# A change to a kernel

A Trainium2 kernel in Tile for eight cores. Each change is traced through the code before it is run; then its result is given, and at the end why.

## The inputs

From the reference program:

~~~python
kernel_name = 'mk_sandwich_d2_jaxref_r8_121982'
~~~

The reference program's inputs, by name, type and shape, before any split over the cores:

~~~text
L0_attn_X: bfloat16 [2, 1024, 128]
L0_attn_W_qkv: bfloat16 [128, 3072]
L0_attn_W_out: bfloat16 [1024, 128]
L0_ffn_norm_weight: bfloat16 [128]
L0_ffn_router_w: bfloat16 [8, 128]
L0_ffn_sw1: bfloat16 [128, 512]
L0_ffn_sb1: bfloat16 [512]
L0_ffn_sw2: bfloat16 [512, 128]
L0_ffn_sb2: bfloat16 [128]
L0_ffn_ew1: bfloat16 [8, 128, 512]
L0_ffn_eb1: bfloat16 [8, 512]
L0_ffn_ew2: bfloat16 [8, 512, 128]
L0_ffn_eb2: bfloat16 [8, 128]
L1_attn_Wq: bfloat16 [2048, 128]
L1_attn_Wk: bfloat16 [2048, 128]
L1_attn_Wv: bfloat16 [2048, 128]
L1_attn_Wo: bfloat16 [128, 2048]
L1_attn_lambda_q1: bfloat16 [8, 128]
L1_attn_lambda_k1: bfloat16 [8, 128]
L1_attn_lambda_q2: bfloat16 [8, 128]
L1_attn_lambda_k2: bfloat16 [8, 128]
L1_attn_rms_scale: bfloat16 [256]
L1_ffn_w1_w: bfloat16 [512, 128]
L1_ffn_w1_s: bfloat16 [512]
L1_ffn_w2_w: bfloat16 [512, 128]
L1_ffn_w2_s: bfloat16 [512]
L1_ffn_h1_w: bfloat16 [512, 512]
L1_ffn_h1_s: bfloat16 [512]
L1_ffn_h2_w: bfloat16 [512, 512]
L1_ffn_h2_s: bfloat16 [512]
L1_ffn_w3_w: bfloat16 [128, 512]
L1_ffn_w3_s: bfloat16 [128]
~~~

## The kernel

This version passes the check below. Parts that the changes do not touch are left out, as marked.

~~~python
import math
import concourse.bass as bass
from concourse import mybir
from concourse.masks import make_identity
AF = mybir.ActivationFunctionType
ALU = mybir.AluOpType
AX = mybir.AxisListType.X
ENG = mybir.EngineType
BF, F16, F32, I32, U32 = (
    mybir.dt.bfloat16,
    mybir.dt.float16,
    mybir.dt.float32,
    mybir.dt.int32,
    mybir.dt.uint32,
)
LAMBDA_INIT = 0.8 - 0.6 * math.exp(-0.3)
GROUPS = [list(range(8))]
SC0 = 0.125
SC1 = 1.0 / math.sqrt(128.0)
ACT_SET = (1, 4, 7)
L0_LIMIT = 68.0
L1_LIMIT = 78.0
F16_LIMIT = 3.0e7
def input_shard_spec():
    every = ("core_a", "core_b", "hbm")
    spec = {
        "L0_attn_W_qkv": (None, every),
        "L0_attn_W_out": (every, None),
        "L1_attn_Wo": (None, every),
    }
    for n in ("Wq", "Wk", "Wv", "lambda_q1", "lambda_k1", "lambda_q2", "lambda_k2"):
        spec["L1_attn_" + n] = (every, None)
    return spec
class Clock:
    def __init__(self):
        self.t = {"P": 0.0, "A": 0.0, "D": 0.0, "G": 0.0}
        self.w, self.r, self.by = {}, {}, {}
        self.mark = 0.0
        self.rate = 1.95
    def cost(self, e, name, out, ins, kw):
        n = out.free_size()
        wide = out.dtype == F32 or any(str(i.space).endswith("PSUM") for i in ins)
        if e == "P":
            l = kw.get("lhsT", ins[0])
            if l.dtype == F32:
                return 4.1 * n / self.rate + 60
            if l.shape[0] == 64:
                return 186.0
            return n / self.rate + (11 if n == 65 else 2)
        if e == "A":
            return 60 + 0.83 * n
        if e == "G":
            return 500.0 if n <= 64 else 150 + 1.1 * n
        n = max([n] + [i.free_size() for i in ins if not i.dtype == BF])
        return 70 + (1.05 if wide else 0.55) * n + 60 * sum(1 for i in ins if i.free_size() == 1)
    def see(self, e, name, a, kw):
        aps = [v for v in a if isinstance(v, bass.AP)]
        out = kw.get("out")
        if out is None:
            if not aps:
                return
            out, aps = aps[0], aps[1:]
        ins = aps + [v for k, v in kw.items() if isinstance(v, bass.AP) and k not in ("out", "accum_out")]
        outs = [out] + ([kw["accum_out"]] if kw.get("accum_out") is not None else [])
        t = self.t[e]
        for i in ins:
            t = max(t, self.w.get(i.name, 0.0) + LAG.get((self.by.get(i.name), e), 100))
        for o in outs:
            t = max(t, self.r.get(o.name, 0.0))
            if self.by.get(o.name) != e:
                t = max(t, self.w.get(o.name, 0.0))
        end = t + self.cost(e, name, out, ins, kw)
        self.t[e] = end
        lat = 120 if e == "P" else 0
        for i in ins:
            self.r[i.name] = max(self.r.get(i.name, 0.0), end)
        for o in outs:
            self.w[o.name] = max(self.w.get(o.name, 0.0), end + lat)
            self.by[o.name] = e
        self.mark = max(self.mark, end + lat)
class Engine:
    def __init__(self, clock, key, eng):
        self.c, self.k, self.e = clock, key, eng
    def __getattr__(self, name):
        f = getattr(self.e, name)
        def call(*a, **kw):
            r = f(*a, **kw)
            self.c.see(self.k, name, a, kw)
            return r
        return call
class Stream:
    def __init__(self, gen, prio, low=False):
        self.gen, self.prio, self.low, self.gate = gen, prio, low, 0.0
LAG = {("D", "D"): 125, ("D", "G"): 150, ("D", "P"): 130, ("D", "A"): 130, ("P", "P"): 0, ("A", "A"): 0, ("G", "G"): 0}
POLL = "poll"
GO = "go"
def kernel(tc, ins, outs):
    nc = tc.nc
    ck = Clock()
    V, S, G, T = Engine(ck, "D", nc.vector), Engine(ck, "A", nc.scalar), Engine(ck, "G", nc.gpsimd), Engine(ck, "P", nc.tensor)
    out = outs[0]
    with (
        tc.tile_pool(name="cst", bufs=1) as cst,
        tc.tile_pool(name="ps", bufs=1, space=bass.MemoryType.PSUM) as ps,
    ):
        cur = {}
        bank = {}
        def free_at(tag):
            n = bank.get(tag, [None])[0]
            return max(ck.w.get(n, 0.0), ck.r.get(n, 0.0))
        def ptile(tag, shape, dt=F32):
            n = 2 if tag == "S" else 1
            t = ps.tile(shape, dt, name="ps" + tag, tag=tag, bufs=n)
            q = bank.setdefault(tag, [])
            if len(q) == n:
                ck.r[t[:].name] = free_at(tag)
                q.pop(0)
            q.append(t[:].name)
            return t
        def wk(shape, dt, name, **kw):
            return cur["wk"].tile(shape, dt, name=name, **kw)
        def st(shape, dt, name, **kw):
            return cur["st"].tile(shape, dt, name=name, **kw)
        x = [cst.tile([128, 8, 128], BF, name="x%d" % b) for b in range(2)]
# ... lines 125 to 127 left out
        W = cst.tile([128, 384], BF, name="W")
        nc.scalar.dma_start(out=W[:], in_=ins["L0_attn_W_qkv"][:, :])
        Wo0 = cst.tile([128, 128], BF, name="Wo0")
# ... lines 131 to 133 left out
        rows = cst.tile([128, 128], BF, name="rows")
        G.memset(rows[:], 0.0)
        wq1 = cst.tile([128, 2, 128], BF, name="wq1")
        wk1 = cst.tile([128, 2, 128], BF, name="wk1")
        wv1 = cst.tile([128, 2, 128], BF, name="wv1")
        wo1 = cst.tile([128, 256], BF, name="wo1")
        def col(n):
            return ins[n].rearrange("(c p) -> c p", p=128)
# ... lines 142 to 163 left out
        ew1 = cst.tile([128, 9, 512], BF, name="ew1")
        ew2 = cst.tile([128, 9, 4, 128], BF, name="ew2")
        b2 = cst.tile([9, 128], BF, name="b2")
        w1n = cst.tile([128, 4, 128], BF, name="w1n")
        w2n = cst.tile([128, 4, 128], BF, name="w2n")
        h1n = cst.tile([128, 4, 512], BF, name="h1n")
        h2n = cst.tile([128, 4, 512], BF, name="h2n")
        w3n = cst.tile([128, 512], BF, name="w3n")
# ... lines 172 to 180 left out
        nc.sync.dma_start(out=h2n[:], in_=ins["L1_ffn_h2_w"].rearrange("(c p) f -> p c f", p=128))
        nc.sync.dma_start(out=w3n[:], in_=ins["L1_ffn_w3_w"][:, :])
        id32 = cst.tile([128, 128], F32, name="id32")
        make_identity(nc, id32[:])
        ones32 = cst.tile([128, 128], F32, name="ones32")
        G.memset(ones32[:], 1.0)
        bd = cst.tile([128, 128], F32, name="bd")
# ... lines 188 to 190 left out
        mhalf = cst.tile([128, 8], F32, name="mhalf")
        G.memset(mhalf[:], -0.5)
        onesb = cst.tile([128, 1], BF, name="onesb")
        G.memset(onesb[:], 1.0)
        iota = cst.tile([128, 8], F32, name="iota")
        for e in range(8):
            G.memset(iota[:, e : e + 1], float(e))
        cbt = [cst.tile([128, 9], F32, name="cbt%d" % r) for r in range(2)]
        for r in range(2):
            G.memset(cbt[r][:, 8:9], 1.0)
        idb = cst.tile([128, 128], BF, name="idb")
        idh = cst.tile([128, 128], F16, name="idh")
# ... lines 203 to 205 left out
        vec = cst.tile([128, 68], F32, name="vec")
        vecb = cst.tile([128, 36], BF, name="vecb")
        nb1 = cst.tile([128, 36], F32, name="nb1")
        gam = cst.tile([128, 1], F32, name="gam")
        gF = cst.tile([128, 1], F32, name="gF")
        cbias = cst.tile([9, 128], F32, name="cbias")
        fi = cst.tile([1, 1], I32, name="fi")
        w1T = cst.tile([128, 512], BF, name="w1T")
        w2T = cst.tile([128, 512], BF, name="w2T")
        h1T = cst.tile([128, 4, 512], BF, name="h1T")
        h2T = cst.tile([128, 4, 512], BF, name="h2T")
        w3T = cst.tile([128, 4, 128], BF, name="w3T")
        held = {}
        side_tags = ["A", "B"]
        timed = [False]
        slots = [False]
        def now():
            return ck.t["P"]
        def acq(*tags):
            while True:
                free = [t for t in tags if not held.get(t) and (not timed[0] or free_at(t) <= now() + 150)]
                if free:
                    t = min(free, key=free_at)
                    held[t] = True
                    return t
                yield POLL
        def rel(t):
            held[t] = False
        def run(g):
            while True:
                try:
                    next(g)
                except StopIteration as e:
                    return e.value
        side = []
        def add(gen, prio, low=False):
            side.append(Stream(gen, prio, low))
            side.sort(key=lambda x: x.prio)
        def pump(lo=-1, hi=99):
            for x in list(side):
# ... lines 246 to 254 left out
                if y is None:
                    x.gate = ck.mark
                elif y is POLL or y is GO:
                    x.gate = 0.0
                    if ck.mark == 0.0 and y is POLL:
                        continue
                else:
                    x.gate = ck.w.get(y[:].name, 0.0)
                return True
            return False
        def wait_for(cond):
            n = 0
            while not cond():
                if not pump():
                    ck.t["P"] += 50
                    n += 1
                    assert n < 20000, [(x.gen.gi_code.co_name, x.gate, now()) for x in side]
        def fill(end, slack, urgent=900):
            first = True
            while first or now() + 300 < end + slack:
                if pump():
                    first = False
                elif now() + 50 < end:
                    ck.t["P"] += 50
                else:
                    break
            while now() + 300 < end + urgent and pump(0, 1.5):
                pass
        def urgent(n, lo=0.0):
            for _ in range(n):
                if not pump(lo, 0.75):
                    break
        def evac(dst, src):
            if timed[0] and not slots[0] and ck.t["A"] < ck.t["D"] + 100:
                S.copy(dst, src)
            else:
                V.tensor_copy(dst, src)
        def exchange(dst, src, pattern, kind):
            with tc.collective(replica_groups=GROUPS, shared_outs=[dst[:]], sems=1) as cc:
                (recv,) = cc.sems
                inc = cc.remote_dma_broadcast_einops(dst[:], src, remote_sem=recv, **{kind: pattern})
                cc.wait_inc(recv, inc, acquire=[dst[:]])
            ck.t["G"] = max(ck.t["G"], ck.w.get(src.name, 0.0)) + 300
            ck.w[dst[:].name] = ck.t["G"] + 3300
        def network(safe):
            D0 = F32 if safe else F16
            D1 = F32 if safe else BF
            sfx = "s" if safe else "f"
            NW = 514 if safe else 520
            def guard():
# ... lines 305 to 320 left out
                m = wk([128, 128], F32, "gm", bufs=1)
                S.copy(m[:], pm[:, 0, :])
                f2 = wk([128, 2], F32, "f2")
                V.tensor_scalar(out=f2[:], in0=pf[:], scalar1=1e17, scalar2=1.0, op0=ALU.min, op1=ALU.max)
# ... lines 325 to 351 left out
            def alloc0(b):
                t = "s" if safe else "%d" % b
                hT[b] = st([128, 8, 128], D0, "hT", tag="hT" + t)
                KT[b] = st([128, 8, 128], D0, "KT", tag="KT" + t)
                QT[b] = st([128, 8, 128], D0, "QT", tag="QT" + t)
                Va[b] = st([128, 8, 2, 65], D0, "Va", tag="Va" + t)
                G.memset(Va[b][:, :, :, 64:65], 1.0)
            xc = [st([128, 128], F32, "xc", tag="xc%d" % b) for b in range(2)]
            mu = [st([128, 2], F32, "mu", tag="mu%d" % b) for b in range(2)]
            def scaled(o, i, g, eng):
                if safe:
                    V.tensor_copy(o, i)
                elif eng == "v":
                    V.tensor_scalar(out=o, in0=i, scalar1=g, scalar2=0.0, op0=ALU.mult, op1=ALU.add)
                else:
                    S.activation(o, i, AF.Copy, scale=g)
            def norm0(b, half, fast):
                sl = slice(4 * half, 4 * half + 4)
                cs = range(4 * half, 4 * half + 4)
                s6 = wk([128, 4, 6], F32, "s6")
                rs = wk([128, 4], F32, "rs0", bufs=2)
# ... lines 373 to 379 left out
                return rs
            def apply0(b, half, rs, act):
                h = wk([128, 4, 128], D0, "h0", tag="h0" + sfx, bufs=2)
                nm = wk([128, 4], F32, "nm0", bufs=2)
                sl = slice(4 * half, 4 * half + 4)
                if act:
                    V.scalar_tensor_tensor(out=nm[:], in0=mv0[b][:, sl, 0], scalar=-1.0, in1=rs[:], op0=ALU.mult, op1=ALU.mult)
                for i in range(4):
                    c = 4 * half + i
                    if act and i >= 2:
                        S.activation(h[:, i, :], x[b][:, c, :], AF.Identity, scale=rs[:, i : i + 1], bias=nm[:, i : i + 1])
                    else:
                        V.tensor_scalar(out=h[:, i, :], in0=x[b][:, c, :], scalar1=mv0[b][:, c, 0:1], scalar2=rs[:, i : i + 1], op0=ALU.subtract, op1=ALU.mult)
                return h
            def flip0(b, half, h, tag, eng):
                pt = ptile(tag, [128, 4, 128], D0)
                for i in range(4):
                    T.transpose(pt[:, i, :], h[:, i, :], ident[D0][:])
                o = hT[b][:, 4 * half : 4 * half + 4, :]
                if eng == "v":
                    V.tensor_copy(o, pt[:])
                else:
                    S.copy(o, pt[:])
            def proj(b, i, half, dst, g, tag, eng):
                pk = ptile(tag, [128, 4, 128])
                T.matmul(pk[:], lhsT=Wd[:, i:384:3], rhs=hT[b][:, 4 * half : 4 * half + 4, :], start=True, stop=True)
                scaled(dst[:, 4 * half : 4 * half + 4, :], pk[:], g, eng)
            def vproj(b, half, tag, eng):
                pk = ptile(tag, [128, 4, 128])
                for i in range(4):
                    T.matmul(pk[:, i, :], lhsT=hT[b][:, 4 * half + i, :], rhs=Wd[:, 2:384:3], start=True, stop=True)
                scaled(Va[b][:, 4 * half : 4 * half + 4, :, 0:64], pk[:].rearrange("p i (h d) -> p i h d", h=2), gF[:], eng)
            def own(b):
                V.tensor_copy(mu[b][:], mv0[b][:, bass.ds(pid, 1), :].rearrange("p a f -> p (a f)"))
                V.tensor_scalar(out=xc[b][:], in0=x[b][:, bass.ds(pid, 1), :].rearrange("p a f -> p (a f)"), scalar1=mu[b][:, 0:1], scalar2=0.0, op0=ALU.subtract, op1=ALU.add)
            def head(b):
                alloc0(b)
                gg = guard() if not safe else iter(())
                rs = [None, None]
                next(gg, None)
                rs[0] = norm0(b, 0, True)
                next(gg, None)
                rs[1] = norm0(b, 1, True)
                next(gg, None)
                h0 = apply0(b, 0, rs[0], not safe)
                next(gg, None)
                flip0(b, 0, h0, "A", "v")
                h1 = apply0(b, 1, rs[1], not safe)
                next(gg, None)
                proj(b, 1, 0, KT[b], gF[:], "O", "v")
                proj(b, 0, 0, QT[b], gam[:], "E", "s")
                flip0(b, 1, h1, "B", "v")
                proj(b, 1, 1, KT[b], gF[:], "A", "s")
                vproj(b, 0, "O", "v")
                vproj(b, 1, "E", "v")
            def head_late(b):
                alloc0(b)
                rs = [norm0(b, half, False) for half in range(2)]
                yield rs[0]
                for half in range(2):
                    h = apply0(b, half, rs[half], False)
                    yield
                    t = yield from acq(*side_tags)
                    flip0(b, half, h, t, "v")
                    rel(t)
                for half in range(2):
                    for i, dst, g in ((1, KT[b], gF), (0, QT[b], gam)):
                        yield hT[b]
                        t = yield from acq(*side_tags)
                        proj(b, i, half, dst, g[:], t, "v")
                        rel(t)
                    yield hT[b]
                    t = yield from acq(*side_tags)
                    vproj(b, half, t, "v")
                    rel(t)
                own(b)
            def safe_probs(score, scale):
                s = ptile("S", [128, 2, 512])
# ... lines 458 to 473 left out
            def send_tile(b):
                snd[b] = st([128, 8, 128], D0, "snd", tag="snds" if safe else "snd%d" % b)
            def normalize(Os):
                On = wk([128, 4, 128], D0, "On", tag="On" + sfx)
                rl = wk([128, 2, 4], F32, "rl0")
                for j in range(2):
                    V.reciprocal(rl[:, j, :], Os[j][:, :, 64])
                for j in range(2):
                    V.tensor_tensor(out=On[:, :, 64 * j : 64 * j + 64], in0=Os[j][:, :, 0:64], in1=rl[:, j, :].unsqueeze(2).to_broadcast([128, 4, 64]), op=ALU.mult)
                return On
            def post0(b, qh, On):
# ... lines 485 to 488 left out
                OT = wk([128, 4, 128], D0, "OT", tag="OT" + sfx)
# ... lines 490 to 503 left out
            def l0_safe(b):
                for qh in range(2):
                    Os = [ptile("OE"[j], [128, 4, 65]) for j in range(2)]
                    for j in range(2):
                        hs = slice(64 * j, 64 * j + 64)
                        for g in range(4):
                            pT = safe_probs(lambda s, n: T.matmul(s[:, n, :], lhsT=QT[b][hs, 4 * qh + g, :], rhs=KT[b][hs, 4 * n : 4 * n + 4, :], start=True, stop=True), SC0)
                            for c in range(8):
                                T.matmul(Os[j][:, g, :], lhsT=pT[:, c, :], rhs=Va[b][:, c, j, :], start=(c == 0), stop=(c == 7))
                    run(post0(b, qh, normalize(Os)))
            var = [None, None]
            def advance(b, o, eps, dt, name, into=None):
                def small(n, w=1):
                    return wk([128, w], F32, n, tag="%s%d" % (n, b), bufs=2)
# ... lines 518 to 564 left out
            def ffn0(b):
                yield rcv[b]
                while b and timed[0] and not free1[0]:
                    yield POLL
                t = yield from acq(*side_tags)
                pf = ptile(t, [128, 128])
# ... lines 571 to 585 left out
                cT = wk([9, 128], F32, "cT", tag="cT%d" % b, bufs=1)
                routed, turned = [False], [False]
                def router():
                    t = yield from acq(*side_tags)
# ... lines 590 to 617 left out
                    yield
                    t = yield from acq(*side_tags)
                    pc = ptile(t, [128, 128])
                    T.transpose(pc[0:9, :], cb[:], id32[:])
                    V.tensor_copy(cT[:], pc[0:9, :])
                    rel(t)
                    turned[0] = True
                if timed[0]:
                    add(router(), 0.45 + 0.2 * b)
                else:
                    yield from router()
                te = yield from acq("A", "B")
                eo = ptile(te, [128, 4, 128])
                hbs, acc = {}, [None]
                def ready_cb():
                    return turned[0] and (not timed[0] or "done" in cbdone)
                def w1(e):
                    t = yield from acq(*side_tags)
                    ph = ptile(t, [128, 4, 128])
                    for c in range(4):
                        T.matmul(ph[:, c, :], lhsT=ew1[:, e, c * 128 : (c + 1) * 128], rhs=nTb[:], start=True, stop=True)
                    hb = wk([128, 4, 128], BF, "hb", tag="hb%d" % (0 if not timed[0] else b), bufs=4)
                    if e in ACT_SET:
                        for c in range(4):
                            S.activation(hb[:, c, :], ph[:, c, :], AF.Relu, bias=vec[:, 4 * e + c : 4 * e + c + 1])
                    else:
                        V.tensor_tensor(out=hb[:], in0=ph[:], in1=nb1[:, 4 * e : 4 * e + 4].unsqueeze(2).to_broadcast([128, 4, 128]), op=ALU.max)
                    hbs[e] = hb
                    rel(t)
                def w2(e):
                    for c in range(4):
                        T.matmul(eo[:, e % 4, :], lhsT=hbs[e][:, c, :], rhs=ew2[:, e, c, :], start=(c == 0), stop=(c == 3 and e < 8))
                    if e == 8:
                        T.matmul(eo[:, 0, :], lhsT=cT[:], rhs=cbias[:], start=False, stop=True)
                def fold(e):
                    na = wk([128, 128], F32, "facc", tag="facc%d" % b, bufs=3)
                    if e == 0:
                        V.tensor_scalar(out=na[:], in0=eo[:, 0, :], scalar1=cb[:, 0:1], scalar2=0.0, op0=ALU.mult, op1=ALU.add)
                    else:
                        V.scalar_tensor_tensor(out=na[:], in0=eo[:, e % 4, :], scalar=cb[:, e : e + 1], in1=acc[0][:], op0=ALU.mult, op1=ALU.add)
                    acc[0] = na
                done = [0]
                def folds(n):
                    while routed[0] and done[0] < n:
                        fold(done[0])
                        done[0] += 1
                def out(e):
                    while done[0] <= e - 4:
                        folds(e - 3)
                        if done[0] <= e - 4:
                            yield POLL
                    yield hbs[e]
                    if e == 8:
                        while not ready_cb():
                            yield POLL
                    w2(e)
                    folds(e)
                for e in range(9):
                    yield from w1(e)
                    if e >= 2:
                        yield from out(e - 2)
                    else:
                        yield GO
                for e in (7, 8):
                    yield from out(e)
                yield
                folds(9)
                rel(te)
                h = advance(b, acc[0][:], 1e-5, D1, "h2", src1[b][:, 0:128])
                yield
                t = yield from acq(*side_tags)
                pt = ptile(t, [128, 128], D1)
                T.transpose(pt[:], h, ident[D1][:])
                V.tensor_copy(src1[b][:, 130:258], pt[:])
                rel(t)
                ag[b] = st([128, 8, 258], D1, "ag", tag="ags" if safe else "ag%d" % b)
                exchange(ag[b], src1[b][:], "R p f -> S p R f", "repeat")
                free1[0] = True
            Q1 = [[None] * 4, [None] * 4]
            cbdone = {}
            free1 = [False]
            prepped = [False]
            P = [{}, {}]
            com = {}
            def l1_q(b):
                for mq in range(4):
                    t = yield from acq(*side_tags)
                    pq = ptile(t, [128, 4, 128])
                    for i in range(4):
                        m = 4 * mq + i
                        T.matmul(pq[:, i, :], lhsT=com["t"][:, m // 2, (m % 2) * 128 : (m % 2) * 128 + 128], rhs=src1[b][:, 130:258], start=True, stop=True)
                    qt = st([128, 4, 128], D1, "q1", tag="q1%d%s" % (mq, "s" if safe else "%d" % b))
                    evac(qt[:], pq[:])
                    Q1[b][mq] = qt
                    rel(t)
            def l1_scores(i):
                b, o, c = i // 16, i // 8 % 2, i % 8
                s = ptile("S", [128, 2, 512])
                for j in range(2):
                    T.matmul(s[:, j, :], lhsT=ag[b][:, c, 130:258], rhs=Q1[b][2 * o + j][:], start=True, stop=True)
                return s
            def l1_exp(i, s):
                b, o, c = i // 16, i // 8 % 2, i % 8
                pt = cur["pp"].tile([128, 8, 128], BF, name="P", tag="P", bufs=20)
                S.activation(pt[:].rearrange("p a b -> p (a b)"), s[:].rearrange("p a b -> p (a b)"), AF.Exp, scale=SC1)
                P[b][o, c] = pt
            oacc = [None, None]
            def l1_values(b, o, done=None):
                Un = wk([128, 4, 128], D1, "Un", tag="Un" + sfx)
                for hh in range(4):
                    h = 4 * o + hh
                    tu = yield from (acq("O", "E") if slots[0] or safe else acq("O", "E", "A", "B"))
                    U = ptile(tu, [128, 2, 129])
                    for i in range(2):
                        if safe:
                            qm = Q1[b][h // 2][:, (2 * h + i) % 4, :]
                            pT = safe_probs(lambda s, n: [T.matmul(s[:, n, 128 * k : 128 * k + 128], lhsT=qm, rhs=ag[b][:, 4 * n + k, 130:258], start=True, stop=True) for k in range(4)], SC1)
                        for c in range(8):
                            l = pT[:, c, :] if safe else P[b][o, c][:, 2 * hh + i, :]
                            T.matmul(U[:, i, :], lhsT=l, rhs=ag[b][:, c, 0:129], start=(c == 0), stop=(c == 7))
                        if i == 0:
                            yield GO
                    rl = wk([128, 2], F32, "rl1")
                    V.reciprocal(rl[:], U[:, :, 128])
                    u2 = wk([128, 128], F32, "u2")
                    V.tensor_scalar(out=u2[:], in0=U[:, 1, 0:128], scalar1=rl[:, 1:2], scalar2=com["lam"][:, h : h + 1], op0=ALU.mult, op1=ALU.mult)
                    V.scalar_tensor_tensor(out=Un[:, hh, :], in0=U[:, 0, 0:128], scalar=rl[:, 0:1], in1=u2[:], op0=ALU.mult, op1=ALU.subtract)
                    rel(tu)
                    if hh % 2 and done is not None:
                        done(Un, hh // 2)
                    if hh < 3:
                        yield GO
                return Un
            def l1_project(b, o, Un, p):
                cm = com["t"]
                t = yield from acq(*side_tags)
                pt = ptile(t, [128, 2, 128], D1)
                for k in range(2):
                    T.transpose(pt[:, k, :], Un[:, 2 * p + k, :], ident[D1][:])
                UT = wk([128, 2, 128], D1, "UT", tag="UT" + sfx)
                V.tensor_copy(UT[:], pt[:])
                rel(t)
                yield
                t = yield from acq(*side_tags)
                pg = ptile(t, [128, 2, 256])
                for k in range(2):
                    T.matmul(pg[:, k, :], lhsT=UT[:, k, :], rhs=cm[:, 4 * o + 2 * p + k, 256:512], start=True, stop=True)
                ms = wk([128, 2], F32, "ms")
                tu = wk([128, 128], F32, "junk2", bufs=1)
                for k in range(2):
                    V.scalar_tensor_tensor(out=tu[:], in0=pg[:, k, 0:128], scalar=1.0 / 256.0, in1=Un[:, 2 * p + k, :], op0=ALU.mult, op1=ALU.mult, accum_out=ms[:, k : k + 1])
                me = wk([128, 2], F32, "me")
                V.tensor_scalar(out=me[:], in0=ms[:], scalar1=1e-5, scalar2=0.0, op0=ALU.add, op1=ALU.add)
                rr = wk([128, 2], F32, "rr")
                G.tensor_tensor(out=rr[:], in0=me[:], in1=mhalf[:, 0:2], op=ALU.pow)
                yield
                for k in range(2):
                    na = wk([128, 128], F32, "oacc%d" % b, tag="oacc%d" % b, bufs=2)
                    if oacc[b] is None:
                        V.tensor_scalar(out=na[:], in0=pg[:, k, 128:256], scalar1=rr[:, k : k + 1], scalar2=0.0, op0=ALU.mult, op1=ALU.add)
                    else:
                        V.scalar_tensor_tensor(out=na[:], in0=pg[:, k, 128:256], scalar=rr[:, k : k + 1], in1=oacc[b][:], op0=ALU.mult, op1=ALU.add)
                    oacc[b] = na
                rel(t)
            def ffn1_a(b):
                h3 = advance(b, oacc[b][:], 1e-5, BF, "h3")
                yield
                t = yield from acq(*side_tags)
                pt = ptile(t, [128, 128], BF)
                T.transpose(pt[:], h3, idb[:])
                h3T = wk([128, 128], BF, "h3T")
                V.tensor_copy(h3T[:], pt[:])
                rel(t)
                yield
                ta = yield from acq(*side_tags)
                pa = ptile(ta, [128, 4, 128])
                for c in range(4):
                    T.matmul(pa[:, c, :], lhsT=w1T[:, c * 128 : (c + 1) * 128], rhs=h3T[:], start=True, stop=True)
                tb = yield from acq(*side_tags)
                pc = ptile(tb, [128, 4, 128])
                for c in range(4):
                    T.matmul(pc[:, c, :], lhsT=w2T[:, c * 128 : (c + 1) * 128], rhs=h3T[:], start=True, stop=True)
                th = wk([128, 4, 128], F32, "th", bufs=1)
                S.activation(th[:], pa[:], AF.Tanh, scale=0.5)
                pm = wk([128, 4, 128], F32, "pm", bufs=1)
                V.tensor_scalar(out=pm[:], in0=pc[:], scalar1=0.5, scalar2=0.0, op0=ALU.mult, op1=ALU.add)
                V.tensor_tensor(out=pm[:], in0=pa[:], in1=pm[:], op=ALU.mult)
                rel(ta)
                rel(tb)
                yield
                hb = wk([128, 4, 128], BF, "hb1", tag="hb1%d" % b, bufs=1)
                for k in range(2):
                    V.scalar_tensor_tensor(out=hb[:, 2 * k : 2 * k + 2, :], in0=th[:, 2 * k : 2 * k + 2, :], scalar=1.0, in1=pm[:, 2 * k : 2 * k + 2, :], op0=ALU.add, op1=ALU.mult)
                return hb
            def ffn1_b(b, hb):
                for wT in (h1T, h2T):
                    t = yield from acq(*side_tags)
                    pa = ptile(t, [128, 4, 128])
                    nb = wk([128, 4, 128], BF, "hb2", tag="hb2%d" % b)
                    for ic in range(4):
                        for oc in range(4):
                            T.matmul(pa[:, oc, :], lhsT=wT[:, ic, oc * 128 : (oc + 1) * 128], rhs=hb[:, ic, :], start=(ic == 0 and oc == 0), stop=(ic == 3), skip_group_check=True)
                    for k in range(2):
                        S.activation(nb[:, 2 * k : 2 * k + 2, :], pa[:, 2 * k : 2 * k + 2, :], AF.Gelu)
                    hb = nb
                    rel(t)
                    yield
                t = yield from acq(*side_tags)
                po = ptile(t, [128, 128])
                for ic in range(4):
                    T.matmul(po[:], lhsT=hb[:, ic, :], rhs=w3T[:, ic, :], start=(ic == 0), stop=(ic == 3))
                x4 = advance(b, po[:], None, BF, "x4")
                rel(t)
                return x4
            def finish(b, x4):
                fin = wk([128, 8, 128], BF, "fin", tag="fin%d" % (0 if safe else b), bufs=1)
                exchange(fin, x4[:], "R p f -> S p R f", "repeat")
                nc.sync.dma_start(out=out[b].rearrange("(r p) f -> p r f", p=128), in_=fin[:])
# ... lines 836 to 889 left out
                    t = yield from acq(*side_tags)
                    pn = ptile(t, [128, 2, 128])
                    for m in range(2):
                        T.matmul(pn[:, m, :], lhsT=a[:, m, :], rhs=a[:, m, :], start=True, stop=True)
                    n1 = wk([128, 2, 128], BF, "N1", bufs=1)
                    V.tensor_copy(n1[:], pn[:])
                    rel(t)
                    yield
                    t = yield from acq(*side_tags)
                    pn2 = ptile(t, [128, 2, 128])
                    for m in range(2):
                        T.matmul(pn2[:, m, :], lhsT=n1[:, m, :], rhs=n1[:, m, :], start=True, stop=True)
                    n2 = wk([128, 2, 128], F32, "N2", bufs=1)
                    V.tensor_copy(n2[:], pn2[:])
                    rel(t)
                    rs = wk([128, 2], F32, "grs1")
                    n3 = wk([128, 128], F32, "N3", bufs=1)
                    for m in range(2):
                        V.scalar_tensor_tensor(out=n3[:], in0=n2[:, m, :], scalar=1.0, in1=n2[:, m, :], op0=ALU.mult, op1=ALU.mult, accum_out=rs[:, m : m + 1])
                    yield
                    t = yield from acq(*side_tags)
                    pt = ptile(t, [128, 2])
                    T.matmul(pt[:], lhsT=ones32[:], rhs=rs[:], start=True, stop=True)
                    g1 = wk([128, 2], F32, "g1")
                    lim = (L1_LIMIT / (128.0 * SC1)) ** 8
                    V.tensor_scalar(out=g1[:], in0=pt[:], scalar1=lim, scalar2=0.0, op0=ALU.is_lt, op1=ALU.add)
                    rel(t)
                    V.tensor_tensor(out=cs[:, 0:256].rearrange("p (a b) -> p a b", a=2), in0=a[:], in1=g1[:].unsqueeze(2).to_broadcast([128, 2, 128]), op=ALU.mult)
                    ok = wk([128, 1], F32, "ok")
                    V.tensor_tensor(out=ok[:], in0=gam[:], in1=g1[:, 0:1], op=ALU.mult)
                    V.tensor_tensor(out=tail[:, 1:2], in0=ok[:], in1=g1[:, 1:2], op=ALU.mult)
                    G.memset(cs[:, 516:520], 0.0)
                com["t"] = st([128, 8, NW], D1, "com")
                exchange(com["t"], cs[:], "R p f -> S p R f", "repeat")
                yield com["t"]
                lam = st([128, 8], F32, "lam")
                tails = com["t"][:, :, 512:514] if safe else com["t"][:, :, 512:516].bitcast(F32)
                V.tensor_copy(lam[:], tails[:, :, 0])
                com["lam"] = lam
                if not safe:
                    oks = wk([128, 8], F32, "oks")
                    V.tensor_copy(oks[:], tails[:, :, 1])
                    om = wk([128, 1], F32, "om")
                    V.tensor_reduce(out=om[:], in_=oks[:], axis=AX, op=ALU.min)
                    yield
                    t = yield from acq(*side_tags)
                    pt = ptile(t, [128, 2])
                    T.matmul(pt[0:1, 0:1], lhsT=om[:], rhs=ones32[:, 0:1], start=True, stop=True)
                    V.tensor_scalar(out=fi[:], in0=pt[0:1, 0:1], scalar1=127.5, scalar2=0.0, op0=ALU.is_lt, op1=ALU.add)
                    rel(t)
            def prep_vec():
                t = yield from acq(*side_tags)
                pv = ptile(t, [128, 128], BF)
                T.transpose(pv[:], rows[:], idb[:])
                V.tensor_copy(vec[:], pv[:, 0:68])
                V.tensor_copy(vecb[:], pv[:, 0:36])
                V.tensor_scalar(out=nb1[:], in0=vec[:, 0:36], scalar1=-1.0, scalar2=0.0, op0=ALU.mult, op1=ALU.add)
                rel(t)
                yield
            def prep_ffn0():
                z = wk([128, 36, 9], BF, "zb", bufs=1)
                G.memset(z[:], 0.0)
                es = [e for e in range(9) if e not in ACT_SET]
                for e in es:
                    G.tensor_copy(z[:, 4 * e : 4 * e + 4, e], vecb[:, 4 * e : 4 * e + 4])
                yield ew2
                t = yield from acq(*side_tags)
                pb = ptile(t, [128, 128])
                for e in es:
                    for c in range(4):
                        T.matmul(pb[0:9, :], lhsT=z[:, 4 * e + c, :], rhs=ew2[:, e, c, :], start=(e == es[0] and c == 0), stop=(e == es[-1] and c == 3))
                V.tensor_tensor(out=cbias[:], in0=pb[0:9, :], in1=b2[:], op=ALU.add)
                rel(t)
                cbdone["done"] = True
                return
                yield
            def prep_ffn1():
                dg = cur["st"].tile([128, 17, 128], BF, name="dg")
                for k in range(0, 17, 4):
                    yield
                    n = min(4, 17 - k)
                    V.tensor_tensor(out=dg[:, k : k + n, :], in0=idb[:].unsqueeze(1).to_broadcast([128, n, 128]), in1=vec[:, 45 + k : 45 + k + n].unsqueeze(2).to_broadcast([128, n, 128]), op=ALU.mult)
                yield w3n
                jobs = []
                for n, k0, dst in ((w1n, 0, w1T), (w2n, 4, w2T)):
                    jobs.append(([n[:, c, :] for c in range(4)], [k0 + c for c in range(4)], dst[:].rearrange("p (a b) -> p a b", a=4)))
                for n, k0, dst in ((h1n, 8, h1T), (h2n, 12, h2T)):
                    for oc in range(4):
                        jobs.append(([n[:, oc, 128 * c : 128 * c + 128] for c in range(4)], [k0 + oc] * 4, dst[:, :, oc * 128 : (oc + 1) * 128]))
                jobs.append(([w3n[:, 128 * c : 128 * c + 128] for c in range(4)], [16] * 4, w3T[:]))
                for blocks, ks, dst in jobs:
                    t = yield from acq(*side_tags)
                    pt = ptile(t, [128, 4, 128])
                    for c in range(4):
                        T.matmul(pt[:, c, :], lhsT=blocks[c], rhs=dg[:, ks[c], :], start=True, stop=True)
                    evac(dst, pt[:])
                    rel(t)
                    if dst is not jobs[-1][2]:
                        yield GO
                prepped[0] = True
            if safe:
                timed[0] = False
                side_tags[:] = ["A", "B", "E", "O"]
                for b in range(2):
                    run(head_late(b)) if b else (head(b), proj(b, 0, 1, QT[b], gam[:], "A", "v"), own(b))
                    l0_safe(b)
                    if b == 0:
                        run(prep_l1())
                    run(ffn0(b))
                    run(l1_q(b))
                    for o in range(2):
                        Un = run(l1_values(b, o))
                        for p in range(2):
                            run(l1_project(b, o, Un, p))
                    x4 = run(ffn1_b(b, run(ffn1_a(b))))
                    finish(b, x4)
                return
            timed[0] = True
            for t, at in ((x[0], 2.6), (W, 2.8), (Wo0, 2.9), (x[1], 3.5), (rows, 10), (wq1, 17), (wk1, 17.5), (wv1, 18), (wo1, 18.5), (ew2, 24), (b2, 25), (ew1, 27), (w1n, 28), (w2n, 28), (h1n, 28), (h2n, 28), (w3n, 28.5)):
                ck.w[t[:].name] = at * 1000.0
            def prep():
                yield rows
                yield from prep_vec()
                add(prep_ffn1(), 9, True)
                add(prep_l1(), 1.4)
            def tail_q0():
                t = yield from acq(*side_tags)
                proj(0, 0, 1, QT[0], gam[:], t, "v")
                rel(t)
                yield
                yield from head_late(1)
                ready1[0] = True
            ready1 = [False]
            def l0_scores(i):
                b, qh, c = i // 16, i // 8 % 2, i % 8
                s = ptile("S", [128, 2, 512])
                for j in range(2):
                    hs = slice(64 * j, 64 * j + 64)
                    T.matmul(s[:, j, :], lhsT=KT[b][hs, c, :], rhs=QT[b][hs, 4 * qh : 4 * qh + 4, :], start=True, stop=True)
                return s
            Os = [None]
            def l0_values(i):
                b, qh, c = i // 16, i // 8 % 2, i % 8
                if c == 0:
                    Os[0] = [ptile("OE"[j], [128, 4, 65]) for j in range(2)]
                for j in range(2):
                    for g in range(4):
                        T.matmul(Os[0][j][:, g, :], lhsT=P[0][i][:, j, g * 128 : (g + 1) * 128], rhs=Va[b][:, c, j, :], start=(c == 0 and g == 0), stop=(c == 7), skip_group_check=True)
                ck.t["P"] += 109
                if c == 7:
                    return normalize(Os[0])
            def post(i, On):
                b, qh = i // 16, i // 8 % 2
                yield On
                yield from post0(b, qh, On)
                if qh == 1:
                    add(ffn0(b), 0.5 + 0.2 * b)
            oct_done = [0]
            left = [4, 4]
            blocks = [0]
            tails = [0]
            def project(b, o, Un, p):
                yield Un
                yield from l1_project(b, o, Un, p)
                left[b] -= 1
            def values(b, o):
                yield from l1_values(b, o, lambda Un, p: add(project(b, o, Un, p), 1))
                oct_done[0] += 1
            def both(b):
                while left[b]:
                    yield POLL
                while b and not exps_done[0]:
                    yield POLL
                while not prepped[0]:
                    yield POLL
                hb = yield from ffn1_a(b)
                while not exps_done[0]:
                    yield POLL
                finish(b, (yield from ffn1_b(b, hb)))
            fins = [None, None]
            exps_done = [False]
            with tc.manual_schedule(engines={ENG.PE, ENG.Activation, ENG.DVE}):
                head(0)
                add(tail_q0(), 2)
                add(prep(), 3)
                own0 = [False]
                slots[0] = True
                ck.rate = 1.95
                ss = {0: l0_scores(0), 1: l0_scores(1)}
                for i in range(32):
                    if i == 0:
                        vnext = 0
                    pt = cur["pp"].tile([128, 2, 512], BF, name="P", tag="P", bufs=20)
                    S.activation(pt[:], ss.pop(i)[:], AF.Exp, scale=SC0)
                    print("EST0", i, ck.t["A"]-900)
                    P[0][i] = pt
                    end = ck.t["A"]
                    urgent(2)
                    while vnext < i and (vnext % 8 or vnext == 0 or vnext < i - 1):
                        On = l0_values(vnext)
                        if On is not None:
                            add(post(vnext, On), 0)
                        vnext += 1
                    if i == 5:
                        own(0)
                    if i == 14:
                        wait_for(lambda: ready1[0])
                    if i == 16:
                        add(prep_ffn0(), 8)
                    fill(end, 500)
                    if i + 2 < 32:
                        ss[i + 2] = l0_scores(i + 2)
                    urgent(3)
                On = l0_values(31)
                slots[0] = False
                ck.rate = 1.3
                add(post(31, On), 0)
                side_tags[:] = ["A", "O", "E", "B"]
                P[0].clear()
                wait_for(lambda: ag[0] is not None and com.get("lam") is not None)
                qd = [False, False]
                def queries(b):
                    yield from l1_q(b)
                    yield ag[b]
                    qd[b] = True
                add(queries(0), 0)
                wait_for(lambda: qd[0])
                slots[0] = True
                ck.rate = 1.95
                ss = {0: l1_scores(0), 1: l1_scores(1)}
                asked = False
                add(both(0), 0.8)
                add(both(1), 0.5)
                for i in range(32):
                    b, o, c = i // 16, i // 8 % 2, i % 8
                    if i == 6:
                        side_tags[:] = ["A", "B"]
                    if i >= 20:
                        wait_for(lambda: 8 * oct_done[0] > i - 20)
                    l1_exp(i, ss.pop(i))
                    print("EST1", i, ck.t["A"]-900)
                    end = ck.t["A"]
                    if c == 7:
                        add(values(b, o), 0)
                    if not asked and ag[1] is not None:
                        asked = True
                        add(queries(1), 0.6)
                    if i == 14:
                        while not qd[1]:
                            if not asked and ag[1] is not None:
                                asked = True
                                add(queries(1), 0.6)
                            wait_for(lambda: qd[1] or (not asked and ag[1] is not None))
                    urgent(2, 0.1)
                    pump(0, 0)
                    urgent(2, 0.1)
                    pump(0.76, 3.5)
                    fill(end, 200, 0)
                    if i + 2 < 32:
                        ss[i + 2] = l1_scores(i + 2)
                    urgent(2, 0.1)
                exps_done[0] = True
                slots[0] = False
                ck.rate = 1.3
                side_tags[:] = ["A", "O", "E", "B"]
                wait_for(lambda: not side)
        with (
            tc.tile_pool(name="fst", bufs=1) as cur["st"],
            tc.tile_pool(name="fwk", bufs=2) as cur["wk"],
            tc.tile_pool(name="fpp", bufs=1) as cur["pp"],
        ):
            network(False)
        held.clear()
        v = nc.values_load(fi[0:1, 0:1], min_val=0, max_val=1)
        with tc.If(v != 0):
            with (
                tc.tile_pool(name="sst", bufs=1) as cur["st"],
                tc.tile_pool(name="swk", bufs=1) as cur["wk"],
            ):
                network(True)
~~~

## The check

Each version is built for the chip and then run in the instruction-level simulator with its race detector on. The run must end, and the outputs must be finite and agree with the reference within bounds. A version can fail by a data race, a semaphore race, a deadlock, NaN or inf, wrong values, a read of memory that it has not written, or a refusal by the build. The simulator fills memory that was never written with NaN and refuses most reads of bytes that still belong to an earlier tile. Tile gives a tile its slot at its first write; tiles of one tag take their slots in the order in which the code first writes them, while other ready work may be reordered; a deadlock over slots is found when the kernel is built.

## Change 1, to the kernel above

~~~diff
--- before.py
+++ after.py
@@ -17,7 +17,7 @@
 GROUPS = [list(range(8))]
 SC0 = 0.125
 SC1 = 1.0 / math.sqrt(128.0)
-ACT_SET = (1, 4, 7)
+ACT_SET = (1, 3, 5, 7)
 L0_LIMIT = 68.0
 L1_LIMIT = 78.0
 F16_LIMIT = 3.0e7
@@ -697,6 +697,7 @@
             cbdone = {}
             free1 = [False]
             prepped = [False]
+            gap = [False]
             P = [{}, {}]
             com = {}
             def l1_q(b):
@@ -969,7 +970,8 @@
                     yield
                     n = min(4, 17 - k)
                     V.tensor_tensor(out=dg[:, k : k + n, :], in0=idb[:].unsqueeze(1).to_broadcast([128, n, 128]), in1=vec[:, 45 + k : 45 + k + n].unsqueeze(2).to_broadcast([128, n, 128]), op=ALU.mult)
-                yield w3n
+                while not gap[0]:
+                    yield POLL
                 jobs = []
                 for n, k0, dst in ((w1n, 0, w1T), (w2n, 4, w2T)):
                     jobs.append(([n[:, c, :] for c in range(4)], [k0 + c for c in range(4)], dst[:].rearrange("p (a b) -> p a b", a=4)))
@@ -982,7 +984,10 @@
                     pt = ptile(t, [128, 4, 128])
                     for c in range(4):
                         T.matmul(pt[:, c, :], lhsT=blocks[c], rhs=dg[:, ks[c], :], start=True, stop=True)
-                    evac(dst, pt[:])
+                    if slots[0]:
+                        V.tensor_copy(dst, pt[:])
+                    else:
+                        S.copy(dst, pt[:])
                     rel(t)
                     if dst is not jobs[-1][2]:
                         yield GO
@@ -1010,7 +1015,7 @@
             def prep():
                 yield rows
                 yield from prep_vec()
-                add(prep_ffn1(), 9, True)
+                add(prep_ffn1(), 3.4, True)
                 add(prep_l1(), 1.4)
             def tail_q0():
                 t = yield from acq(*side_tags)
@@ -1058,15 +1063,16 @@
             def both(b):
                 while left[b]:
                     yield POLL
-                while b and not exps_done[0]:
+                while b and not (exps_done[0] and half[0]):
                     yield POLL
                 while not prepped[0]:
                     yield POLL
                 hb = yield from ffn1_a(b)
+                half[0] = True
                 while not exps_done[0]:
                     yield POLL
                 finish(b, (yield from ffn1_b(b, hb)))
-            fins = [None, None]
+            half = [False]
             exps_done = [False]
             with tc.manual_schedule(engines={ENG.PE, ENG.Activation, ENG.DVE}):
                 head(0)
@@ -1101,6 +1107,7 @@
                         ss[i + 2] = l0_scores(i + 2)
                     urgent(3)
                 On = l0_values(31)
+                gap[0] = True
                 slots[0] = False
                 ck.rate = 1.3
                 add(post(31, On), 0)
~~~

### Trace

1. The diff in order.
 - `ACT_SET = (1, 3, 5, 7)`: selects which experts in `w1` use ScalarE, and which join `es` in `prep_ffn0`.
 - `gap = [False]`: a new Python flag with no device memory.
 - `prep_ffn1`: `yield w3n` becomes a poll on `gap[0]`.
 - `prep_ffn1`: `evac` becomes VectorE when `slots[0]`, otherwise `S.copy`; touches one PSUM tag per job and `w1T, w2T, h1T, h2T, w3T`.
 - `prep`: priority 9 becomes 3.4.
 - `both`: batch 1 also waits on `half[0]`, set after `ffn1_a(0)`; `fins` goes and `half` arrives.
 - After `l0_values(31)`: `gap[0] = True`.

2. ACT_SET. Does any expert get its bias twice or not at all? Experts in the set compute `AF.Relu` with `bias=vec[:, 4 * e + c ...]`, that is relu(x+b). The others compute `max(x, nb1)` with `nb1 = -vec`, which equals relu(x+b) − b, so b·W2 is missing.
 - `es = [e for e in range(9) if e not in ACT_SET]` is now 0, 2, 4, 6, 8. Column e of `z` receives `vecb[:, 4e:4e+4]` for these only; columns 1, 3, 5, 7 stay zero from the memset.
 - The `pb` group starts at `es[0]` = 0, c = 0, and stops at `es[-1]` = 8, c = 3, so both flags still fall on real matmuls, 20 of them. Row e of `pb` is b·W2 for the five and 0 for the rest; `b2` is added to all nine.
 - Expert 3 moves to ScalarE and has no correction; expert 4 moves to VectorE and gains one. Both places read the same tuple.

3. Operands of the moved experts. `vec` is fp32 [128,68]; e = 5 reads columns 20 to 23 and e = 3 reads 12 to 15. The bias is a [128,1] column and the input is PSUM fp32, both legal for ScalarE by the Trainium skill's activation page. `hb` is bf16 in SBUF. For e = 4, `nb1[:, 16:20]` broadcasts to [128,4,128], with only `ph` in PSUM. `vec` and `nb1` are written whole in `prep_vec`. The safe network uses the same tuple and the `cbias` that the fast network left in `cst`.

4. Slots of `hb`. Bufs is 4 and `w1(e)` is followed by `out(e - 2)`. At e = 4, tiles 2, 3, 4 are live; at e = 8, tiles 6, 7, 8. The engine that writes them does not alter the count.

5. Removed `yield w3n`. Did it guard the DMA data? It gave the scheduling model a gate through `ck.w`; it emits no wait. Tile derives the semaphore between the `w3n`, `h1n`, `h2n`, `w1n`, `w2n` loads and the matmuls from the accesses themselves. The data ordering survives the removal.

6. The `gap` poll. Can something need `prep_ffn1` before `gap` is set? `prepped[0]` is read only in `both`, added after the L1 scores begin, well after `gap[0] = True`.
 - Waits inside the L0 loop: `wait_for(lambda: ready1[0])` at i = 14 needs `tail_q0` and `head_late(1)`, neither of which touches `prepped`.
 - While polling, the stream yields POLL with nothing emitted; the printed lines of `pump` reset its gate to 0 and `continue`, so lower-priority streams such as `prep_ffn0` at 8 are still reached. The treatment of `low` is left out.
 - `gap` is assigned in `network` before either stream runs, and the final `wait_for(lambda: not side)` comes after it is true.

7. Priority 3.4 ahead of `prep_ffn0` at 8. Could `ffn0(0)` starve waiting for `cbdone`? `prep_ffn1` has 2 + 8 + 1 = 11 jobs after `gap`; each yields GO at most once and then the stream ends. `prep_ffn0` then runs, if it has not already run during L0 from i = 16. `out(8)` polls meanwhile, and the polling emits nothing. The delay is finite.
 - `pump(0.76, 3.5)` now includes the stream inside L1, so leftover jobs can finish there.

8. PSUM tags. Does a job hold a bank while another stream needs it? A job acquires `t`, emits four matmuls, one copy and `rel(t)` with no yield between, so nothing is held across streams. Each matmul writes 128 columns of the 512-column bank with `start=True`, one complete product per slice. `first_mm` clears bits and not data, per the Trainium skill's PSUM page, so the four slices survive. The copy follows all four in Tile's dependences, and the bank's next tile waits for that copy.
 - `S.copy(dst, pt[:])` reads PSUM fp32 and writes bf16 SBUF. For `h1T[:, :, oc*128:(oc+1)*128]` the destination is [128,4,128] with row step 512, matching `pt`. Job 0 fills `w1T`, job 2 fills `h1T` column block 0, job 10 fills `w3T`. All slices are covered once.
 - Neighbours on ScalarE are exponentials, expert Relus or copies on other tiles; its manual order is the trace order, in which every producer precedes its consumer.

9. `half`. Is the name shadowed? `norm0`, `apply0`, `flip0`, `proj`, `vproj` take it as a parameter and `head_late` binds it locally. `both` has no local binding, so it reads the network-level list, created before any stream from `both` runs. `fins` has no printed use.

10. Can the two `both` streams block each other? Batch 0 needs `left[0] == 0` and `prepped`, then `ffn1_a(0)`, and sets `half[0]` before its own poll on `exps_done`. Batch 1 needs `exps_done` and `half[0]`. `exps_done` is set by the main loop after i = 31, which waits for `oct_done` through `values`, not `both`. There is no cycle. Batch 0 ignores `half` because of `b and`.
 - Setting `half[0] = True` for b = 1 is harmless.

11. Two tags in `ffn1_a`. It holds `ta` and polls for `tb` with `side_tags` A and B in L1. Could `ffn0(1)` still hold its `te`? At i = 14 the loop waits for `qd[1]`, which needs `ag[1]`, and `rel(te)` precedes that. `left[0]` reaches 0 only after `values(0, 1)` added at i = 15. `l1_project` may hold one bank across a yield but releases without acquiring another. So `tb` always arrives.

12. Single-buffer tiles `th` and `pm`. `ffn1_a(1)` now begins only after `ffn1_a(0)` has emitted its last read of both, in `hb`. The first write for batch 1 follows every read of batch 0 in code order, so the slots turn over. The tiles inside `advance` are left out; serialising its calls for `h3` narrows the interleavings.

13. Forecast. No fault was met. The riskiest new access is the ScalarE evacuation into the transposed weights combined with the late `gap` start; it closes by `prepped[0] = True` after the last job, by Tile's dependences, and by the absence of any yield between `acq` and `rel`. The bias change closes on the shared `ACT_SET` in `w1` and `es`. What remains is the unseen body of `pump`. The version is expected to pass.

Verdict before the run: it passes the check (chance of passing: 90 in 100).

### Result

The version passed the check.

## Why change 1 passed

A near version deadlocked:

~~~text
concourse.bass_interp.DeadlockException: Deadlock detected!
Tile th_2382 (needed by I-2383, InstActivation from kernel.py::87) is waiting for a slot of tag 'th' (without tag= or offset=, a tile's tag is its name) of pool 'fwk' (bufs=1); all of that tag's slots are held by th_2367.
Tile pm_2384 (needed by I-2385, InstTensorScalarPtr from kernel.py::87) is waiting for a slot of tag 'pm' (without tag= or offset=, a tile's tag is its name) of pool 'fwk' (bufs=1); all of that tag's slots are held by pm_2369.
If the tiles on a line above must be live at the same time, raise bufs= for their tag or give some of them another tag.
[cut]
~~~

From that version to this one:

~~~diff
--- before.py
+++ after.py
@@ -1016,5 +1016,5 @@
                 yield rows
                 yield from prep_vec()
-                add(prep_ffn1(), 9, True)
+                add(prep_ffn1(), 3.4, True)
                 add(prep_l1(), 1.4)
             def tail_q0():
@@ -1064,13 +1064,14 @@
                 while left[b]:
                     yield POLL
-                while b and not exps_done[0]:
+                while b and not (exps_done[0] and half[0]):
                     yield POLL
                 while not prepped[0]:
                     yield POLL
                 hb = yield from ffn1_a(b)
+                half[0] = True
                 while not exps_done[0]:
                     yield POLL
                 finish(b, (yield from ffn1_b(b, hb)))
-            fins = [None, None]
+            half = [False]
             exps_done = [False]
             with tc.manual_schedule(engines={ENG.PE, ENG.Activation, ENG.DVE}):
~~~

The place that could break is `ffn1_a`: `th` and `pm` are single-buffered (`bufs=1`). A `yield` stands between their writes and the last reads, in the loop that fills `hb`. If both batches are inside at once, the second batch's `S.activation(th[:], ...)` can be emitted before the first batch's `hb` reads. That write, and the VectorE write of `pm` that follows it, then wait for slots whose release depends on VectorE instructions emitted later. PE, ScalarE and VectorE keep that order under `tc.manual_schedule`, so VectorE stands at the `pm` write and never reaches those reads.

The near run shows this. `th_2382` waits for the slot held by `th_2367`, and `pm_2384` for the one held by `pm_2369`. Each call of `ffn1_a` makes one `th` and one `pm`, so both batches' calls were open together. There the only wait that batch 1 had beyond those of batch 0 was `exps_done[0]`; a late `prepped[0]`, on which both batches wait, is the likely way they came to enter together.

This version adds `half[0]`, set only after `ffn1_a(0)` returns, when the `hb` reads are already emitted. Batch 1 cannot start before that. The priority 3.4 also brings the weight jobs into `pump(0.76, 3.5)`, so `prepped[0]` likely arrives earlier; no run separates the two edits. In the kernel before the change, batch 0 was likely through `ffn1_a` before `exps_done`, since the weight jobs were not held for `gap`. The rule comes from the code and the message.

The trace in hindsight. The forecast was right. Step 12 decided it: batch 1's first `th` and `pm` writes come after batch 0's last reads of them, and step 10 shows that `half` makes no cycle. Recounted and holding: 20 matmuls in `pb`, 11 weight jobs, `hb` tiles 2, 3, 4 at e = 4 and 6, 7, 8 at e = 8. Step 13 ranked the ScalarE evacuation as the riskiest access; the near run points to `th` and `pm`, which step 12 had already closed. Steps 6, 7 and 13 lean on `pump`, partly left out, and step 12 on `advance`. The pass settles those doubts for the build and the simulator; no chip run is shown.

To carry over. When a change shifts when two generator streams start, check each `bufs=1` tile that they share and that lives across a `yield`: under a manual engine order, the second stream's first write must be emitted after the first stream's last read wherever that read would otherwise stand behind that write on the same engine or depend on work behind it.
